# A change to a kernel

A Trainium2 kernel in raw Bass. Each change is traced through the code before it is run; then its result is given, and at the end why.

## The inputs

The reference program's inputs, by name, type and shape:

~~~text
x: float32 [2, 1024, 640]
ctx_768: float32 [2, 2048, 384]
L0_xattn_Wq: float32 [640, 640]
L0_xattn_Wk: float32 [384, 640]
L0_xattn_Wv: float32 [384, 640]
L0_xattn_Wq_ca: float32 [4, 640]
L0_xattn_Wk_ca: float32 [384, 640]
L0_xattn_Wv_ca: float32 [384, 640]
L0_xattn_Wout: float32 [640, 640]
L0_xattn_b_out: float32 [640]
~~~

## The kernel

This version passes the check below. Parts that the changes do not touch are left out, as marked.

~~~python
from contextlib import ExitStack
from dataclasses import dataclass
from typing import Callable
import concourse.bass as bass
from concourse import mybir
import numpy as np
F32 = mybir.dt.float32
F32R = mybir.dt.float32r
ALU = mybir.AluOpType
ACT = mybir.ActivationFunctionType
AX = mybir.AxisListType.X
P = 128
B, SQ, HID = 2, 1024, 640
SKV, CD, NT = 2048, 384, 4
SK = SKV - NT
NH = 8
D = HID // NH
SCALE = float(D) ** -0.5
MC, KC = HID // P, CD // P
HT = NH * NT
K3 = 3 * HT
CH = 512
HALF = HID // 2
KT = SKV // P
LASTK = SK - (KT - 1) * P
ST = SQ // P
G = B * NH
DA = D + 1
LO_A = P - D
LO_B = D - LO_A
SHIFT = D + LO_B
RING = 5
MAX_FROM = 6
PB = 4
PF = 3
NA = 3
MXN = ST * SKV // CH
STEPS = MXN + 1
PHASE = 512
FIRST_PIECES = (2, 3, 2, 3, 3, 2, 3, 3, 2, 3, 3, 3)
EARLY = 4
POOL_T = (4, 9, 14)
SPLIT_AT = 1
SLOTS = (1, 0, 2, 3)
FOLD_AT = {0: (0, 1, 2), 1: (3, 4, 5), 2: (6, 7), 3: (8, 9)}
GROUPS_AT = {("q", 1): (0, 1, 2, 3, 4), ("k", 2): (0, 2, 4), ("v", 2): (1, 4, 7), ("k", 3): (1,)}
def gather_index():
    return np.linspace(0, CD - 1, SQ).astype(np.int64)
def token_row(h):
    return 32 * (h % 4) + 16 * (h // 4)
def quarter(h):
    return slice(32 * (h % 4), 32 * (h % 4 + 1))
def products(a, b):
    return ((a[0], b[0]), (a[0], b[1]), (a[1], b[0]))
# ... lines 55 to 61 left out
class Scope:
    def __init__(self, nc, stack, sems):
        self.nc, self.stack, self.sems = nc, stack, sems
    def sb(self, name, shape, dt=F32):
        return self.stack.enter_context(self.nc.sbuf_tensor(name, shape, dt))
    def place_before(self, name, shape, dt=F32):
        with self.nc.sbuf_tensor(name, shape, dt) as t:
            return t
    def place_row(self, *tensors):
        with ExitStack() as row:
            return [row.enter_context(self.nc.sbuf_tensor(*t)) for t in tensors]
    def align(self, name):
        free = -(-self.nc.sbuf_base // 32) * 32
        if free % PHASE:
            self.sb(name, [P, (PHASE - free % PHASE) // 4])
    def psum(self, name, shape, dt=F32):
        return self.stack.enter_context(self.nc.psum_tensor(name, shape, dt))
    def sem(self, name):
        return self.sems.enter_context(self.nc.semaphore(name))
class Heads:
    def __init__(self, s, spare, spare2, b1, eye, mrow):
        sb, sem = s.sb, s.sem
        self.a = [sb(f"a{r}", [P, SKV + SQ], F32R) for r in range(2)]
        self.b = [sb("b0", [P, SKV + SQ], F32R), b1]
        self.v_s = [self.value_pair(s, 0)]
        self.one = sb("one", [P, 1])
        self.mpart = sb("mpart", [P, 2, ST, SKV // CH])
        self.mtop = sb("mtop", [P, 2, ST])
        self.mneg = sb("mneg", [P, 2, ST], F32R)
        self.eye, self.mrow = eye, mrow
        self.qk_in = [sem(f"at_qk_in{r}") for r in range(NA)]
        self.qkb_in = [sem(f"at_qkb_in{p}") for p in range(2)]
        self.neg_in = [sem(f"at_neg_in{p}") for p in range(2)]
        self.v_in = [sem(f"at_v_in{p}") for p in range(2)]
        self.one_done, self.kb_ones = sem("at_one"), sem("at_kb_ones")
        self.mx_full, self.mx_done = sem("at_mx_full"), sem("at_mx_done")
        self.mtop_done, self.neg_done, self.eye_done = sem("at_mtop"), sem("at_neg"), sem("at_eye")
        self.o_raw = [spare2[0:DA, 0:SQ], spare[0:DA, 0:SQ]]
        self.den = [None, sb("den1", [P, ST])]
        self.rden = [None, sb("rden1", [P, ST])]
        self.rbc = spare[0:D, SQ:2 * SQ]
        self.o_act = sem("at_o_act")
        self.den_in = [sem(f"at_den_in{p}") for p in range(2)]
        self.rden_done = [sem(f"at_rden{p}") for p in range(2)]
        self.rden_out, self.rbc_in, self.norm_done = sem("at_rden_out"), sem("at_rbc_in"), sem("at_norm")
        self.hs_out = [sem(f"at_hs_out{p}") for p in range(2)]
        self.s_full, self.e_done, self.ph_done = sem("at_s_full"), sem("at_exp"), sem("at_ph")
        self.pv_done = sem("at_pv")
    @staticmethod
    def value_pair(s, p):
        return s.sb(f"v{p}", [P, 2, KT, DA], F32R)
    def second(self, s):
        s.align("small_pad")
        self.a.append(s.sb("a2", [P, SKV + SQ], F32R))
        self.v_s.append(self.value_pair(s, 1))
        self.den[0], self.rden[0] = s.sb("den0", [P, ST]), s.sb("rden0", [P, ST])
    def keys_a(self, g):
        return self.a[g % NA][:, 0:SKV]
    def queries_a(self, g):
        return self.a[g % NA][:, SKV:SKV + SQ]
    def keys_b(self, g):
        return self.b[g % 2][:, 0:SKV]
    def queries_b(self, g):
        return self.b[g % 2][:, SKV:SKV + SQ]
    def fill_ones(self, pool, p):
        pool.memset(self.keys_b(p)[3 * 32:SHIFT + 1, :].bitcast(F32), 1.0).then_inc(self.kb_ones, 1)
    def load_a(self, sp, scratch, g):
        r = lambda off, n: bass.ds(g * D + off, n)
        f = lambda x: x.bitcast(F32)
        qa, ka = self.queries_a(g), self.keys_a(g)
        for dst, src in (
            (f(qa[0:D, :]), scratch["qh"][r(0, D), :]),
            (f(qa[D:P, :]), scratch["qh"][r(0, LO_A), :]),
            (f(ka[0:D, :]), scratch["kh"][r(0, D), :]),
            (f(ka[D:P, :]), scratch["kl"][r(0, LO_A), :]),
        ):
            sp.dma_start(dst, src).then_inc(self.qk_in[g % NA], 16)
    def load_b(self, sp, scratch, g):
        r = lambda off, n: bass.ds(g * D + off, n)
        f = lambda x: x.bitcast(F32)
        qb, kb = self.queries_b(g), self.keys_b(g)
        for dst, src in (
            (f(qb[0:D, :]), scratch["ql"][r(0, D), :]),
            (f(qb[D:SHIFT, :]), scratch["qh"][r(LO_A, LO_B), :]),
            (f(kb[0:D, :]), scratch["kh"][r(0, D), :]),
            (f(kb[D:SHIFT, :]), scratch["kl"][r(LO_A, LO_B), :]),
        ):
            sp.dma_start(dst, src).then_inc(self.qkb_in[g % 2], 16)
    def load_v(self, sp, scratch, g):
        for i, src in enumerate((scratch["vh"], scratch["vl"])):
            sp.dma_start(self.v_s[g % 2][:, i].rearrange("p t d -> p (t d)").bitcast(F32), src[g, :, :]).then_inc(self.v_in[g % 2], 16)
    def a_loaded(self, pe, g):
        pe.wait_ge(self.qk_in[g % NA], (g // NA + 1) * 64)
    def shift(self, sp, g):
        p = g % 2
        sp.wait_ge(self.mx_done, (g + 1) * STEPS)
        sp.dma_start(self.queries_b(g)[SHIFT:SHIFT + 1, :].rearrange("o (t q) -> o t q", q=P).bitcast(F32),
                     self.mrow[:, p, :].bitcast(F32)).then_inc(self.neg_in[p], 16)
# ... lines 160 to 177 left out
    def max_piece(self, dve, mx_ps, g, k):
        n = g * STEPS + k
        at = mx_ps[n % 2]
        dve.wait_ge(self.mx_full, n + 1)
        if k < MXN:
            qt, c = divmod(k, SKV // CH)
            w = min(CH, SK - c * CH)
            dve.tensor_reduce(self.mpart[:, g % 2, qt, c:c + 1], at[:, 0:w], AX, ALU.max).then_inc(self.mx_done, 1)
        else:
            dve.tensor_copy(self.mrow[:, g % 2, :], at[0:ST, 0:P]).then_inc(self.mx_done, 1)
    def top(self, dve, g):
        p = g % 2
        dve.wait_ge(self.mx_done, g * STEPS + MXN)
        dve.tensor_reduce(self.mtop[:, p, :], self.mpart[:, p], AX, ALU.max).then_inc(self.mtop_done, 1)
        dve.wait_ge(self.mtop_done, g + 1)
        dve.tensor_scalar(self.mneg[:, p, :], self.mtop[:, p, :], -1.0, None, ALU.mult).then_inc(self.neg_done, 1)
        dve.wait_ge(self.neg_done, g + 1)
    def invert(self, dve, g):
        p = g % 2
        dve.wait_ge(self.den_in[p], (g // 2 + 1) * 16)
        dve.reciprocal(self.rden[p][:], self.den[p][:]).then_inc(self.rden_done[p], 1)
# ... lines 199 to 211 left out
    def normalise(self, pool, g):
        p = g % 2
        pool.wait_ge(self.rbc_in, (g + 1) * 16)
        pool.tensor_tensor(self.o_raw[p][0:D, :], self.o_raw[p][0:D, :], self.rbc[:], ALU.mult
                           ).then_inc(self.norm_done, 1)
        pool.wait_ge(self.norm_done, g + 1)
    def put(self, eng, scratch, g):
        p = g % 2
        eng.wait_ge(self.norm_done, g + 1)
        eng.dma_start(scratch["hs"][g * D:(g + 1) * D, :], self.o_raw[p][0:D, :]).then_inc(self.hs_out[p], 16)
def project(nc, outer, kept, w, d, scratch):
    NS = SKV // CH
    NQ = SQ // CH
    with ExitStack() as stack:
# ... lines 226 to 261 left out
        def with_maxima(some, c):
            for i, job in enumerate(some):
                jobs.append(job)
                if i in GROUPS_AT.get((job[0], c), ()):
                    top, kc, u = maxima.pop(0)
                    jobs.extend(("m", u, (4 * top + r, kc, u)) for r in range(4))
# ... lines 268 to 274 left out
        NJ = len(jobs)
# ... lines 276 to 280 left out
        def read_ctx(c):
            return last["v", c] + 1 + NJ if c >= 0 else last["v", c + NS] + 1
        def read_x(c):
            return last["u", c] + 1 + NJ if c >= 0 else last["u", c + NQ] + 1
        NSP, NR = len(split_jobs), len(ring_jobs)
# ... lines 286 to 288 left out
        def gpsimd(pool):
            pool.sem_inc(ctx_lo, 3)
            pool.sem_inc(x_lo, 1)
            for b in range(B):
                for c in range(NS):
                    if b == 0 and c == 1:
                        pool.wait_ge(w_in[3], 16)
                    if b == 0 and c == 2:
                        pool.wait_ge(ctx0_lo, KC)
                    pool.wait_ge(ctx_lo, b * NS + c + 1)
                    if b or c:
                        pool.dma_start(ctx_f[c % 2][:], ctxT[:, b:b + 1, :, c * CH:(c + 1) * CH]
                                       ).then_inc(ctx_in[c % 2], 16)
                    if c < NQ and (b or c):
                        q = c
                        if b == 0:
                            pool.wait_ge(full, last["v", 0] + 1 + NJ)
                        pool.wait_ge(x_lo, b * NQ + q + 1)
                        pool.dma_start(x_f[:], xT[:, bass.ds(b, 1), :, q * CH:(q + 1) * CH]
                                       ).then_inc(x_in, 16)
                    if b == 0 and c == 0:
                        pool.wait_ge(wk_lo, KC)
                        pool.wait_ge(w_lo, 2)
                        pool.memset(v_t[:, 0, :, :, :, D:DA], 1.0).then_inc(v_ones, 1)
                        pool.wait_ge(v_ones, 1)
                        pool.memset(v_t[:, 1, :, :, :, D:DA], 0.0).then_inc(v_ones, 1)
                    if b == 0 and c == 1:
                        pool.wait_ge(w_lo, 3)
                        pool.dma_start(ca_raw[:].rearrange("p (b n) -> p b n", b=B),
                                       d["ca_rows"].rearrange("b k n -> k b n")).then_inc(ca_in, 16)
            pool.wait_ge(ca1_done, NH)
            pool.wait_ge(top_done, 2 * B)
            shift_tokens(pool, kept, ca1, B - 1)
        def sync(sp):
            for k in range(KC):
                sp.dma_start(stages[0][1][:, k, :], d["wk"][k * P:(k + 1) * P, :]).then_inc(wk_in[k], 16)
            for n, (name, stage) in list(enumerate(stages))[1:]:
                sp.dma_start(stage, d[name].rearrange("(m p) n -> p m n", p=P)).then_inc(w_in[n], 16)
                if name == "wqca":
                    sp.dma_start(marks[:], d["marks"]).then_inc(marks_in, 16)
                    sp.dma_start(x_f[:], xT[:, 0:1, :, 0:CH]).then_inc(x0_in, 16)
            for b in range(B):
                nr = ns = 0
                for n, (kind, c, m) in enumerate(jobs):
                    if (b, kind, c, m) == (B - 1, "k", NQ, 0):
                        sp.wait_ge(full, b * NJ + read_x(NQ - 1))
                        sp.wait_ge(x_lo, B * NQ + 1)
                        sp.dma_start(kept["wqT"][:], d["wqT"].rearrange("(m p) n -> p m n", p=P)
                                     ).then_inc(kept["wqT_in"], 16)
                        x1 = d["x_ones"].rearrange("b (t p) (h d) -> b p t h d", p=P, d=DA)[B - 1]
                        for t in range(ST):
                            sp.dma_start(kept["xn1"][:, t], x1[:, t]).then_inc(kept["xn1_in"][t // 2], 16)
                        for name in ("wkca", "caT", "mask", "wvca"):
                            sp.dma_start(kept[name], d[name].rearrange("(m p) n -> p m n", p=P)
                                         ).then_inc(kept["small_in"], 16)
                    if kind in "kq":
                        hi, lo = ring[nr % RING]
                        to = scratch["kh"], scratch["kl"]
                        if kind == "q":
                            to = scratch["qh"], scratch["ql"]
                        at = (bass.ds(b * HID + m * P, P), slice(c * CH, (c + 1) * CH))
                        sp.wait_ge(hi_done, b * NSP + ns + 1)
                        sp.dma_start(to[0][at], hi[:].bitcast(F32)).then_inc(ring_out[nr % RING], 16)
                        sp.wait_ge(done, b * NJ + n + 1 + 8)
                        sp.dma_start(to[1][at], lo[:].bitcast(F32)).then_inc(ring_out[nr % RING], 16)
                        nr += 1
                    if kind in "kquv":
                        ns += 1
                    if kind == "v" and m[0] == CH // P - 1:
                        u = m[1]
                        if (b, c, u) == (0, 0, 0):
                            sp.wait_ge(v_ones, 2)
                        sp.wait_ge(done, b * NJ + n + 1 + 8)
                        some, at = bass.ds(b * NH + u * NH // 2, NH // 2), c * CH // P * DA
                        for i, to in enumerate((scratch["vh"], scratch["vl"])):
                            sp.dma_start(to[some, :, at:at + CH // P * DA].rearrange("h p n -> p h n"),
                                         v_t[:, i, u].rearrange("p h t d -> p h (t d)")
                                         ).then_inc(v_out[u], 16)
# ... lines 367 to 371 left out
            def split_ctx(b, c):
                act.wait_ge(ctx_in[c % 2], (b * (NS // 2) + c // 2 + c % 2) * 16)
                act.wait_ge(full, b * NJ + read_ctx(c - 2))
                act.activation(ctx_s[c % 2][0][:], ctx_f[c % 2][:, 0], ACT.Copy).then_inc(ctx_hi, 1)
            def split_x(b, q):
                if b or q:
                    act.wait_ge(x_in, (b * NQ + q) * 16)
                else:
                    act.wait_ge(x0_in, 16)
                act.wait_ge(full, b * NJ + read_x(q - 1))
                act.activation(x_s[0][:], x_f[:, 0], ACT.Copy).then_inc(x_hi, 1)
            def split_ca():
                act.wait_ge(ca_in, 16)
                act.activation(ca[:], ca_raw[:], ACT.Identity, scale=marks[:, 3:4]).then_inc(ca_hi, 1)
            def spread_ca(h):
                if h == 0:
                    act.wait_ge(ca_lo, 1)
                spread_tokens(act, kept, ca1, B - 1, h).then_inc(ca1_done, 1)
# ... lines 390 to 394 left out
            def split_w(n):
                name, stage = stages[n]
                act.wait_ge(w_in[n], 16)
                act.activation(w[name][0][:], stage, ACT.Copy).then_inc(w_hi, 1)
# ... lines 399 to 443 left out
        def vector(dve):
            def split_ctx(b, c):
                dve.wait_ge(ctx_hi, b * NS + c)
                hi, lo = ctx_s[c % 2]
                dve.tensor_tensor(lo[:], ctx_f[c % 2][:, 0], hi[:].bitcast(F32), ALU.subtract).then_inc(ctx_lo, 1)
            def split_x(b, q):
                dve.wait_ge(x_hi, b * NQ + q + 1)
                hi, lo = x_s
                dve.tensor_tensor(lo[:], x_f[:, 0], hi[:].bitcast(F32), ALU.subtract).then_inc(x_lo, 1)
            def split_ca():
                dve.wait_ge(ca_hi, 1)
                dve.scalar_tensor_tensor(out=ca[:], in0=ca_raw[:], scalar=marks[:, 4:5],
                                         in1=ca[:].bitcast(F32), op0=ALU.mult, op1=ALU.add).then_inc(ca_lo, 1)
            def negate_top(b):
                dve.wait_ge(done, b * NJ + last_m + 1 + 8)
                dve.tensor_reduce(top[:], part[:], AX, ALU.max).then_inc(top_done, 1)
                dve.wait_ge(top_done, b * 2 + 1)
                dve.tensor_scalar(kept["ntop"][:, b, :], top[:], -1.0, None, ALU.mult).then_inc(top_done, 1)
                dve.wait_ge(top_done, b * 2 + 2)
# ... lines 463 to 471 left out
            def split_w(n):
                name, stage = stages[n]
                dve.wait_ge(w_hi, n)
                dve.tensor_tensor(w[name][1][:], stage, w[name][0][:].bitcast(F32),
                                  ALU.subtract).then_inc(w_lo, 1)
# ... lines 477 to 479 left out
            for b in range(B):
                nr = ns = 0
                for n, (kind, c, m) in enumerate(jobs):
# ... lines 483 to 516 left out
                    else:
                        hi, lo = ring[nr % RING]
                        dve.tensor_tensor(lo[:], bank[:], hi[:].bitcast(F32), ALU.subtract).then_inc(done, 1)
                        nr += 1
                    ns += 1
        def tensor(pe):
            def first_keys():
                for k in range(KC):
                    for i, (a, y) in enumerate(products(w["wk"], ctx_s[0])):
# ... lines 526 to 532 left out
                        for m in range(MC):
                            mm = pe.matmul(banks[m][:], a[:, k, m * P:(m + 1) * P], y[:, k, :],
                                           start=k == 0 and i == 0, stop=k == KC - 1 and i == 2)
                            if k == KC - 1 and i == 2:
                                mm.then_inc(full, 1)
            pe.sem_inc(done, 8)
            pe.sem_inc(full, NJ)
            for b in range(B):
                for n, (kind, c, m) in enumerate(jobs):
# ... lines 542 to 565 left out
                    for k in range(nk):
# ... lines 567 to 581 left out
                        for i, (a, y) in enumerate(pairs):
                            mm = pe.matmul(to, a, y, start=k == 0 and i == 0, stop=k == nk - 1 and i == 2)
                    mm.then_inc(full, 1)
        def written(eng):
            eng.wait_ge(full, (B + 1) * NJ)
            for i in range(RING):
                eng.wait_ge(ring_out[i], 32 + B * NR // RING * 32)
            for i in range(2):
                eng.wait_ge(v_out[i], B * NS * 32)
        def evicted(pe, left):
            pe.wait_ge(done, B * NJ + 8 - left)
        return Stage(sync, gpsimd, scalar, vector, tensor), written, evicted
def spread_tokens(act, kept, to, b, h):
    at = (b * 2 + h // 4) * CD
    return act.activation(to[:, h * CD:(h + 1) * CD], kept["ca"][:, at:at + CD].bitcast(F32), ACT.Copy,
                          scale=kept["marks"][:, 5 + h % 4:6 + h % 4])
def shift_tokens(eng, kept, ca, b):
    for h in range(NH):
        r = token_row(h) + 3 * NT
        row = ca[r:r + 1, h * CD:(h + 1) * CD].rearrange("o (p c) -> o p c", c=KC)
        eng.dma_start(row.bitcast(F32), kept["ntop"][:, b, h * KC:(h + 1) * KC].bitcast(F32)
                      ).then_inc(kept["ntop_in"][b][h], 16)
def tokens(nc, outer, kept, at, written, evicted, d, scratch):
    with ExitStack() as stack:
# ... lines 606 to 626 left out
        s_ps = [s.psum(f"s_ps{i}", [P, 2, CH]) for i in range(2)]
# ... lines 628 to 646 left out
        for c in range(KC):
            q = np.flatnonzero(idx // P == c)
            lo, hi = int(q[0]), int(q[-1]) + 1
            cuts = [lo, CH, hi] if lo < CH < hi else [lo, hi]
            spans += [(c, a, z) for a, z in zip(cuts, cuts[1:])]
        order = (1, 0)
        heads = [(b, h) for b in order for h in range(NH)]
        rows = lambda a: a.rearrange("(m p) n -> p m n", p=P)
        def maxima(k):
            k -= MAX_FROM * pairs
            return [k] if 0 <= k < STEPS else []
        def folded(n):
            return 4 * (n + 1) + (n >= NH) + 5 * (n > NH)
        def sync(sp):
            xv = d["x_ones"].rearrange("b (t p) (h d) -> b p t h d", p=P, d=DA)
            def values(b):
                for t in range(ST):
                    sp.dma_start(xn[b][:, t], xv[b, :, t]).then_inc(xn_in[b][t // 2], 16)
            written(sp)
            sp.dma_start(kept["wk2"][:], d["wk2_frame"]).then_inc(wk2_in, 16)
            sp.dma_start(eye_f[:], d["eye"]).then_inc(eye_in, 16)
            sp.wait_ge(wk2_full, 1)
            sp.dma_start(wout[:], rows(d["wout"])).then_inc(wout_in, 16)
            at.load_a(sp, scratch, 0)
            values(0)
            sp.wait_ge(kept["ca_lo"], 1)
            sp.dma_start(onehot_f, d["onehot"]).then_inc(oh_in, 16)
            sp.wait_ge(at.kb_ones, 1)
            at.load_b(sp, scratch, 0)
            at.load_v(sp, scratch, 0)
            at.load_a(sp, scratch, 1)
            sp.wait_ge(ca0_done, NH)
            shift_tokens(sp, kept, ca[0], 0)
            at.shift(sp, 0)
        def gpsimd(pool):
            written(pool)
            at.fill_ones(pool, 0)
            pool.wait_ge(at.kb_ones, 1)
            pool.memset(at.one[:], 1.0).then_inc(at.one_done, 1)
            pool.wait_ge(at.one_done, 1)
            pool.wait_ge(eye_in, 16)
            pool.tensor_tensor(at.eye[:], eye_f[:], at.one[:].to_broadcast([P, P]), ALU.mult).then_inc(at.eye_done, 1)
            pool.wait_ge(oh_in, 16)
            pool.tensor_tensor(onehot[:], onehot_f, at.one[:].to_broadcast([P, SQ]), ALU.mult).then_inc(oh_done, 1)
        def scalar(act):
            def raw_out(n):
                act.wait_ge(pv_done, (n + 1) * pairs)
                if n >= 2:
                    act.wait_ge(t_full, n - 1)
                act.activation(raw[n % 2][:], acc_ps[n % 2], ACT.Copy).then_inc(raw_done, 1)
            def exp2(i):
                b = order[i]
                act.wait_ge(d2_done, i + 1)
                act.activation(s2[:, b], s2[:, b], ACT.Exp, scale=SCALE).then_inc(e2_done, 1)
            def vw_out(k):
                b, u = divmod(k, 2)
                act.wait_ge(vw_full, k + 1)
                act.activation(kept["vw"][:, b, u * HALF:(u + 1) * HALF], f_ps[u][0:K3, 0:HALF],
                               ACT.Copy).then_inc(vw_hi, 1)
            def copy_gathered(i):
                b = order[i]
                act.wait_ge(g_full, i + 1)
                act.activation(kept["p2g"][:, b, :], s_ps[b][0:K3].rearrange("p u n -> p (u n)"),
                               ACT.Copy).then_inc(g_done, 1)
# ... lines 711 to 734 left out
            def chained(ins):
                steps[0] += 1
                ins.then_inc(step, 1)
                dve.wait_ge(step, steps[0])
            def fold(n):
                b, h = heads[n]
                dve.wait_ge(t_full, n + 1)
                chained(dve.reciprocal(rden[:, n % 2, :], t_ps[n % 2][:, :, HT]))
                for c in range(KC):
                    r = rden[:, n % 2, c:c + 1]
                    if h == 0:
                        chained(dve.tensor_scalar(s2[:, b, c, :], t_ps[n % 2][:, c, 0:HT], r, None, ALU.mult))
                    else:
                        chained(dve.scalar_tensor_tensor(out=s2[:, b, c, :], in0=t_ps[n % 2][:, c, 0:HT], scalar=r,
                                                         in1=s2[:, b, c, :], op0=ALU.mult, op1=ALU.add))
            def center(b):
                v = s2[:, b].rearrange("p c (h t) -> p (c h) t", t=NT)
                chained(dve.tensor_reduce(t2[:, b, :], v, AX, ALU.max))
                dve.tensor_tensor(v, v, t2[:, b, :, None].to_broadcast([P, KC * NH, NT]),
                                  ALU.subtract).then_inc(d2_done, 1)
            def weigh(i, b):
                v = s2[:, b].rearrange("p c (h t) -> p (c h) t", t=NT)
                dve.wait_ge(e2_done, i + 1)
                chained(dve.tensor_reduce(t2[:, b, :], v, AX, ALU.add))
                chained(dve.reciprocal(r2[:, b, :], t2[:, b, :]))
                by = r2[:, b, :].rearrange("p (c h) -> p c h", c=KC)[:, :, :, None].to_broadcast([P, KC, NH, NT])
                w = s2[:, b].rearrange("p c (h t) -> p c h t", t=NT)
                chained(dve.tensor_tensor(w, w, by, ALU.mult))
                for r in range(2):
                    chained(dve.tensor_copy(p2[:, b, :, r], w))
                dve.tensor_tensor(p2[:, b, :, 2], w, p2[:, b, :, 0].bitcast(F32), ALU.subtract).then_inc(p2_done, 1)
            def low_vw(k):
                b, u = divmod(k, 2)
                dve.wait_ge(vw_hi, k + 1)
                to = kept["vw"][HT:2 * HT, b, u * HALF:(u + 1) * HALF]
                dve.tensor_tensor(to, f_ps[u][HT:2 * HT, 0:HALF], to.bitcast(F32),
                                  ALU.subtract).then_inc(vw_done, 1)
# ... lines 772 to 808 left out
        def tensor(pe):
            def fold_tokens(group):
                if group == 0:
                    pe.wait_ge(kept["small_in"], 64)
                i, m = divmod(group, MC)
                wt = (wkca, wvca)[i]
                for c in range(KC):
                    mm = pe.matmul(f_ps[i][:, m * B * NT:(m + 1) * B * NT], wt[:, c, m * P:(m + 1) * P],
                                   caT[:, c, :], start=c == 0, stop=c == KC - 1)
                if m == MC - 1:
                    mm.then_inc(tok_full, 1)
            def fold_keys():
                pe.wait_ge(wqT_in, 16)
                pe.wait_ge(bd_done, 4 * B)
                for h in range(NH):
                    for m in range(MC):
                        mm = pe.matmul(f_ps[0][0:D, h * B * HT:(h + 1) * B * HT], wqT[:, m, h * D:(h + 1) * D],
                                       bd[0][:, m].rearrange("p b h t -> p (b h t)"),
                                       start=m == 0, stop=m == MC - 1)
                mm.then_inc(wk2_full, 1)
            def fold_values(b, u):
                pe.wait_ge(wout_in, 16)
                if b:
                    pe.wait_ge(vw_done, u + 1)
                for m in range(MC):
                    own = bd[1][:, m, b].rearrange("p r h t -> p (r h t)")
                    mm = pe.matmul(f_ps[u][0:K3, 0:HALF], own,
                                   wout[:, m, u * HALF:(u + 1) * HALF], start=m == 0, stop=m == MC - 1)
                mm.then_inc(vw_full, 1)
            def gather(i):
                b = order[i]
                pe.wait_ge(p2_done, i + 1)
                pe.wait_ge(e_done, total - 1 + (b == (total - 1) % 2))
                for c, a, z in spans:
                    mm = pe.matmul(s_ps[b][0:K3, a // CH, a % CH:a % CH + z - a],
                                   p2[:, b, c].rearrange("p r h t -> p (r h t)"),
                                   onehot[:, a:z], start=True, stop=True)
                mm.then_inc(g_full, 1)
            def scores(k):
                n, j = divmod(k, pairs)
                b, h = heads[n]
                if j == 0:
                    pe.wait_ge(ntop_in[b][h], 16)
                if k < 2:
                    evicted(pe, 4 - 2 * k)
                else:
                    pe.wait_ge(e_done, k - 1)
                for t in range(2):
                    st = 2 * j + t
                    mm = pe.matmul(s_ps[k % 2][:, t, 0:CD],
                                   kept["u"][:, b * SQ + st * P:b * SQ + (st + 1) * P],
                                   ca[b][:, h * CD:(h + 1) * CD], start=True, stop=True)
                mm.then_inc(s_full, 1)
            def token_scores(n):
                b, h = heads[n]
                if n == 0:
                    pe.wait_ge(wk2_done, B)
                pe.wait_ge(raw_done, n + 1)
                for c in range(KC):
                    mm = pe.matmul(t_ps[n % 2][:, c, :], raw[n % 2][:, c * P:(c + 1) * P],
                                   kept["wk2"][:, b, h, :], start=True, stop=True)
                mm.then_inc(t_full, 1)
            total = len(heads) * pairs
            scores(0)
            for k in range(total):
# ... lines 874 to 885 left out
                for t in range(2):
                    mm = pe.matmul(acc_ps[n % 2], xn[b][:, 2 * j + t, h, :], p1[k % 3][:, t, :],
                                   start=j == 0 and t == 0, stop=j == pairs - 1 and t == 1)
                mm.then_inc(pv_done, 1)
                for m in maxima(k):
                    if m == 0:
# ... lines 892 to 908 left out
        def folded_values(pe):
            pe.wait_ge(vw_done, 2 * B)
        def gathered(eng, n):
            eng.wait_ge(g_done, n)
        return Stage(sync, gpsimd, scalar, vector, tensor), folded_values, gathered
def pieces(n):
    if n < KT - EARLY:
        return [(1, k) for k in range(sum(FIRST_PIECES[:n]), sum(FIRST_PIECES[:n + 1]))]
    g, t = divmod(n + EARLY, KT)
    each = MXN // KT
    rows = [None, (g, MXN)] if t == 0 and g < G else []
    return rows + ([(g + 1, each * t + k) for k in range(each)] if g + 1 < G else [])
def attend(nc, outer, kept, at, wout, folded_values, gathered, d, scratch):
    assert sum(FIRST_PIECES) == MXN and len(FIRST_PIECES) == KT - EARLY
    with ExitStack() as stack:
        s = Scope(nc, stack, outer.sems)
        at.second(s)
        v_s, o_raw = at.v_s, at.o_raw
        wout_f = kept["ca_f"][:].rearrange("p (m n) -> p m n", m=MC)
        prob = kept["probs"]
        s.align("v1_pad")
        prob_hi = s.sb("prob_hi", [P, PB, SQ], F32R)
        prob_lo = s.sb("prob_lo", [P, PB, SQ], F32R)
        at.prob_hi = prob_hi
        ph, pl = [prob_hi[:, i] for i in range(PB)], [prob_lo[:, i] for i in range(PB)]
        wide = [s.psum(f"at_ps{i}", [P, 2, CH]) for i in range(4)]
        s_ps = [wide[i][:].rearrange("p u n -> p (u n)") for i in (0, 2)]
        mx_ps = [wide[1][:, i] for i in range(2)]
        o_ps = wide[3][0:DA].rearrange("p u n -> p (u n)")
        at.wide = wide
        s_full, e_done, ph_done, pv_done = at.s_full, at.e_done, at.ph_done, at.pv_done
        pl_dve, pl_pool = s.sem("at_pl_dve"), s.sem("at_pl_pool")
        wout_in, wout_hi, wout_lo = s.sem("at_wout_in"), s.sem("at_wout_hi"), s.sem("at_wout_lo")
        N = G * KT
        keys = lambda n: P if n % KT < KT - 1 else LASTK
        on_pool = [n % KT in POOL_T and n < N - KT for n in range(N)]
        def wait_low(eng, n):
            if on_pool[n]:
                eng.wait_ge(pl_pool, on_pool[:n + 1].count(True))
            else:
                eng.wait_ge(pl_dve, on_pool[:n + 1].count(False))
        def make_low(eng, n, sem):
            r = keys(n)
            eng.wait_ge(e_done, n + 1)
            eng.tensor_tensor(pl[n % PB][0:r, :], prob[n % PF][0:r, :], ph[n % PB][0:r, :].bitcast(F32),
                              ALU.subtract).then_inc(sem, 1)
        def sync(sp, prefetch):
            gathered(sp, B)
            sp.wait_ge(at.kb_ones, 2)
            at.load_b(sp, scratch, 1)
            at.load_a(sp, scratch, 2)
            at.load_v(sp, scratch, 1)
            sp.dma_start(wout_f, d["wout"].rearrange("(m p) n -> p m n", p=P)).then_inc(wout_in, 16)
            at.shift(sp, 1)
            for g in range(1, G):
                sp.wait_ge(s_full, g * KT)
                if g + 2 < G:
                    at.load_a(sp, scratch, g + 2)
                else:
                    prefetch(sp, g + 2 - G)
                if g + 1 < G:
                    at.load_b(sp, scratch, g + 1)
                at.spread(sp, scratch, g - 1)
                if g + 1 < G:
                    sp.wait_ge(pv_done, g * KT)
                    at.load_v(sp, scratch, g + 1)
                at.put(sp, scratch, g - 1)
                if g + 1 < G:
                    at.shift(sp, g + 1)
        def gpsimd(pool):
            def split_wout(k):
                m, low = divmod(k, 2)
                hi, lo = wout
                if low:
                    pool.wait_ge(wout_hi, m + 1)
                    pool.tensor_tensor(lo[:, m, :], wout_f[:, m, :], hi[:, m, :].bitcast(F32),
                                       ALU.subtract).then_inc(wout_lo, 1)
                else:
                    pool.wait_ge(wout_in, 16)
                    pool.tensor_tensor(hi[:, m, :], wout_f[:, m, :], at.one[:].to_broadcast([P, HID]),
                                       ALU.mult).then_inc(wout_hi, 1)
            gathered(pool, B)
            at.fill_ones(pool, 1)
            pool.wait_ge(at.kb_ones, 2)
            for n in range(N):
                g, t = divmod(n, KT)
                if n + 1 < N and on_pool[n + 1]:
                    make_low(pool, n + 1, pl_pool)
                if t == 6 and 1 <= g <= 2 * MC:
                    split_wout(g - 1)
                if t == 11 and g:
                    at.normalise(pool, g - 1)
            pool.wait_ge(wout_lo, MC)
        def scalar(act):
            def exp(n, between=lambda: None):
                r = keys(n)
                act.wait_ge(s_full, n + 1)
                if n >= PB:
                    act.wait_ge(pv_done, n + 1 - PB)
                act.activation(ph[n % PB][0:r, :], s_ps[n % 2][0:r, :], ACT.Exp, scale=SCALE
                               ).then_inc(ph_done, 1)
                between()
                if n >= PF:
                    wait_low(act, n - PF)
                act.activation(prob[n % PF][0:r, :], s_ps[n % 2][0:r, :], ACT.Exp, scale=SCALE
                               ).then_inc(e_done, 1)
            def take(g):
                act.wait_ge(pv_done, (g + 1) * KT)
                if g >= 2:
                    act.wait_ge(at.hs_out[g % 2], 16 * (g // 2))
                act.activation(o_raw[g % 2][:], o_ps, ACT.Copy).then_inc(at.o_act, 1)
            exp(0)
            exp(1)
# ... lines 1022 to 1028 left out
        def vector(dve, early_split):
            def split(n):
                if n < N and not on_pool[n]:
                    make_low(dve, n, pl_dve)
            split(0)
            for n in range(N):
                g, t = divmod(n, KT)
                todo = [piece for piece in pieces(n) if piece]
                first = SPLIT_AT if todo and todo[0][1] < MXN else 0
                for h, k in todo[:first]:
                    at.max_piece(dve, mx_ps, h, k)
                split(n + 1)
                for h, k in todo[first:]:
                    at.max_piece(dve, mx_ps, h, k)
                if todo and todo[-1][1] == MXN - 1:
# ... lines 1044 to 1047 left out
                    early_split(dve, t)
        def tensor(pe):
            def scores(n, between):
                g, t = divmod(n, KT)
                r = keys(n)
                if t == 0:
                    at.a_loaded(pe, g)
                    pe.wait_ge(at.qkb_in[g % 2], (g // 2 + 1) * 64)
                    pe.wait_ge(at.neg_in[g % 2], (g // 2 + 1) * 16)
                if n >= 2:
                    pe.wait_ge(e_done, n - 1)
                for a, y, first in ((at.keys_a(g), at.queries_a(g), True), (at.keys_b(g), at.queries_b(g), False)):
                    rows = P if first else SHIFT + 1
                    for u in range(2):
                        mm = pe.matmul(s_ps[n % 2][0:r, u * CH:(u + 1) * CH], a[0:rows, t * P:t * P + r],
                                       y[0:rows, u * CH:(u + 1) * CH], start=first, stop=not first)
                    if first:
                        between()
                mm.then_inc(s_full, 1)
            def values(n, between):
                g, t = divmod(n, KT)
                r = keys(n)
                if t == 0:
                    pe.wait_ge(at.v_in[g % 2], (g // 2 + 1) * 32)
                    if g:
                        pe.wait_ge(at.o_act, g)
                pe.wait_ge(ph_done, n + 1)
                hi, lo = v_s[g % 2][:, 0], v_s[g % 2][:, 1]
                for m, (a, y) in enumerate(((hi, ph), (lo, ph), (hi, pl))):
                    if y is pl:
                        wait_low(pe, n)
                    for u in range(2):
                        mm = pe.matmul(o_ps[:, u * CH:(u + 1) * CH], a[0:r, t, :],
                                       y[n % PB][0:r, u * CH:(u + 1) * CH],
                                       start=t == 0 and m == 0, stop=t == KT - 1 and m == 2)
                    if m < 2:
                        between()
                mm.then_inc(pv_done, 1)
            pe.wait_ge(at.kb_ones, 1)
            folded_values(pe)
            scores(0, lambda: None)
            gathered(pe, 1)
            scores(1, lambda: None)
            gathered(pe, B)
            for n in range(N):
                todo = pieces(n)
                def between():
                    piece = todo.pop(0) if todo else None
                    if piece:
                        at.score_piece(pe, mx_ps, *piece)
                if n == 0:
                    between()
                    between()
                if n + 2 < N:
                    scores(n + 2, between)
                values(n, between)
                while todo:
                    between()
        return Stage(sync, gpsimd, scalar, vector, tensor)
def output(nc, outer, kept, at, wout, d, scratch, out):
    with ExitStack() as stack:
        s = Scope(nc, stack, outer.sems)
        bias = kept["u_flat"][:, 0:HID]
        x_t = [kept["u_flat"][:, (1 + i) * HID:(2 + i) * HID] for i in range(2)]
        o_t = [a[:, 0:HID] for a in kept["probs"]]
        NO, NU, TU, NT_OUT = len(o_t), B * SQ // CH, CH // P, B * ST
        unit = lambda a: a[:, 0:MC * CH].rearrange("p (m n) -> p m n", m=MC)
        values = lambda p: at.v_s[p][:].rearrange("p i t d -> p (i t d)")
        whole = [unit(a) for a in (at.a[1], at.b[0], at.a[0], values(1))]
        high = [unit(a) for a in (at.a[2], values(0), at.b[1], at.prob_hi[:].rearrange("p i n -> p (i n)"))]
        hs_v = scratch["hs"].rearrange("(b m p) q -> b p m q", m=MC, p=P)
        halves = SQ // CH
        N, LAST = G * KT, NT_OUT - 1
        bias_in = s.sem("o_bias_in")
        hs_in = [s.sem(f"o_hs_in{i}") for i in range(NU)]
        x_in = [s.sem(f"o_x_in{p}") for p in range(2)]
        hi, lo = [s.sem(f"o_hi{i}") for i in range(NU)], [s.sem(f"o_lo{i}") for i in range(NU)]
        xb, full, done = s.sem("o_xb"), s.sem("o_full"), s.sem("o_done")
        o_out = [s.sem(f"o_out{i}") for i in range(NO)]
        def load_unit(sp, i):
            b, q = divmod(i, halves)
            sp.dma_start(whole[i].bitcast(F32), hs_v[b, :, :, q * CH:(q + 1) * CH]).then_inc(hs_in[i], 16)
        def load_x(eng, n):
            b, t = divmod(n, ST)
            eng.dma_start(x_t[n % 2], d["x"][b, t * P:(t + 1) * P, :]).then_inc(x_in[n % 2], 16)
        def prefetch(sp, i):
            if i == 0:
                for p in range(2):
                    sp.wait_ge(at.hs_out[p], 16 * NH // 2)
            load_unit(sp, i)
            if i == 0:
                sp.dma_start(bias, d["bias"].to_broadcast([P, HID])).then_inc(bias_in, 16)
                for n in range(2):
                    load_x(sp, n)
        def high_part(dve, i, m):
            if m == 0:
                dve.wait_ge(hs_in[i], 16)
            dve.tensor_copy(high[i][:, m], whole[i][:, m].bitcast(F32)).then_inc(hi[i], 1)
        def low_part(dve, i, m):
            dve.wait_ge(hi[i], m + 1)
            dve.tensor_tensor(whole[i][:, m], whole[i][:, m].bitcast(F32), high[i][:, m].bitcast(F32),
                              ALU.subtract).then_inc(lo[i], 1)
        def early_split(dve, t):
            first = KT - 2 * MC
            if t == first:
                dve.wait_ge(at.s_full, (G - 1) * KT)
            if t == first + MC:
                dve.wait_ge(at.pv_done, (G - 1) * KT)
            if t >= first:
                i, m = divmod(t - first, MC)
                high_part(dve, i, m)
                low_part(dve, i, m)
        def sync(sp):
            at.spread(sp, scratch, G - 1)
            at.put(sp, scratch, G - 1)
            for p in range(2):
                sp.wait_ge(at.hs_out[p], 16 * G // 2)
            sp.wait_ge(at.s_full, N)
            load_unit(sp, 2)
            sp.wait_ge(at.pv_done, N)
            load_unit(sp, 3)
        def gpsimd(pool):
            def add_bias(n):
                pool.wait_ge(x_in[n % 2], (n // 2 + 1) * 16)
                pool.tensor_tensor(x_t[n % 2], x_t[n % 2], bias, ALU.add).then_inc(xb, 1)
            pool.wait_ge(bias_in, 16)
            pool.wait_ge(lo[1], MC)
            for n in range(2):
                add_bias(n)
            at.normalise(pool, G - 1)
            for n in range(2, NT_OUT):
                add_bias(n)
        def scalar(act):
            for n in range(NT_OUT):
                act.wait_ge(done, n + 1)
                rows, cols = slice(n * P, (n + 1) * P), slice(0, HALF if n == LAST else HID)
                act.dma_start(out[rows, cols], o_t[n % NO][:, cols]).then_inc(o_out[n % NO], 16)
                if n + 2 < NT_OUT:
                    load_x(act, n + 2)
                i = {TU: 2, TU + 2: 3}.get(n)
                if i:
                    act.wait_ge(hs_in[i], 16)
                    if i == NU - 1:
                        act.wait_ge(at.pv_done, N)
                    act.activation(high[i], whole[i].bitcast(F32), ACT.Copy).then_inc(hi[i], MC)
            act.wait_ge(done, NT_OUT + 1)
            act.dma_start(out[LAST * P:(LAST + 1) * P, HALF:HID], o_t[LAST % NO][:, HALF:HID]
# ... lines 1195 to 1218 left out
        def tensor(pe):
            for n in range(NT_OUT):
# ... lines 1221 to 1231 left out
                if t == 0:
                    pe.wait_ge(lo[i], MC)
                    pe.wait_ge(hi[i], MC)
                tokens_of = slice(t * P, (t + 1) * P)
                for us in ((0, 1),) if n < LAST else ((0,), (1,)):
# ... lines 1237 to 1241 left out
                    for u in us:
                        mm = pe.matmul(ps[:, u, 0:HALF], kept["p2g"][:, b, q * P:(q + 1) * P],
                                       kept["vw"][:, b, u * HALF:(u + 1) * HALF], start=False, stop=True)
                    mm.then_inc(full, 1)
        return Stage(sync, gpsimd, scalar, vector, tensor), prefetch, early_split
def program(nc, d, out):
    dram = lambda name, shape: nc.dram_tensor(name, shape, F32, kind="Internal").ap()
# ... lines 1249 to 1312 left out
        at = Heads(s, x_flat, x_hi_flat, b1, eye, mrow)
# ... lines 1314 to 1319 left out
            def _(sp):
                projecting.sync(sp)
                asking.sync(sp)
                attending.sync(sp, prefetch)
                ending.sync(sp)
            @block.gpsimd
            def _(pool):
                projecting.gpsimd(pool)
                asking.gpsimd(pool)
                attending.gpsimd(pool)
                ending.gpsimd(pool)
            @block.scalar
            def _(act):
                projecting.scalar(act)
                asking.scalar(act)
                attending.scalar(act)
                ending.scalar(act)
            @block.vector
            def _(dve):
                projecting.vector(dve)
                asking.vector(dve)
                attending.vector(dve, early_split)
                ending.vector(dve)
            @block.tensor
            def _(pe):
                projecting.tensor(pe)
                asking.tensor(pe)
                attending.tensor(pe)
                ending.tensor(pe)
# ... lines 1349 to 1379 left out
def kernel(x, ctx_768, L0_xattn_Wq, L0_xattn_Wk, L0_xattn_Wv, L0_xattn_Wq_ca, L0_xattn_Wk_ca,
# ... lines 1381 to 1387 left out
    for name, v in layouts(*a).items():
        arrays[f"in_{name}"] = np.ascontiguousarray(v)
        d[name] = nc.dram_tensor(f"in_{name}", v.shape, mybir.dt.from_np(v.dtype), kind="ExternalInput").ap()
    out = nc.dram_tensor("out", (B, SQ, HID), F32, kind="ExternalOutput").ap()
# ... lines 1392 to 1395 left out
~~~

## The check

Each version is built for the chip and then run in the instruction-level simulator with its race detector on. The run must end, and the outputs must be finite and agree with the reference within bounds. A version can fail by a data race, a semaphore race, a deadlock, NaN or inf, wrong values, a read of memory that it has not written, or a refusal by the build. The simulator fills memory that was never written with NaN and refuses most reads of bytes that still belong to an earlier tile.

## Change 1, to the kernel above

~~~diff
--- before.py
+++ after.py
@@ -83,7 +83,8 @@
         sb, sem = s.sb, s.sem
         self.a = [sb(f"a{r}", [P, SKV + SQ], F32R) for r in range(2)]
         self.b = [sb("b0", [P, SKV + SQ], F32R), b1]
-        self.v_s = [self.value_pair(s, 0)]
+        self.v_flat, self.v_s = [], []
+        self.value_pair(s, 0)
         self.one = sb("one", [P, 1])
         self.mpart = sb("mpart", [P, 2, ST, SKV // CH])
         self.mtop = sb("mtop", [P, 2, ST])
@@ -107,13 +108,14 @@
         self.hs_out = [sem(f"at_hs_out{p}") for p in range(2)]
         self.s_full, self.e_done, self.ph_done = sem("at_s_full"), sem("at_exp"), sem("at_ph")
         self.pv_done = sem("at_pv")
-    @staticmethod
-    def value_pair(s, p):
-        return s.sb(f"v{p}", [P, 2, KT, DA], F32R)
+    def value_pair(self, s, p):
+        n = 2 * KT * DA
+        self.v_flat.append(s.sb(f"v{p}", [P, n + P - DA], F32R))
+        self.v_s.append(self.v_flat[p][:, 0:n].rearrange("p (i t d) -> p i t d", i=2, t=KT))
     def second(self, s):
         s.align("small_pad")
         self.a.append(s.sb("a2", [P, SKV + SQ], F32R))
-        self.v_s.append(self.value_pair(s, 1))
+        self.value_pair(s, 1)
         self.den[0], self.rden[0] = s.sb("den0", [P, ST]), s.sb("rden0", [P, ST])
     def keys_a(self, g):
         return self.a[g % NA][:, 0:SKV]
@@ -124,7 +126,11 @@
     def queries_b(self, g):
         return self.b[g % 2][:, SKV:SKV + SQ]
     def fill_ones(self, pool, p):
-        pool.memset(self.keys_b(p)[3 * 32:SHIFT + 1, :].bitcast(F32), 1.0).then_inc(self.kb_ones, 1)
+        pool.memset(self.keys_b(p)[3 * 32:P, :].bitcast(F32), 1.0).then_inc(self.kb_ones, 1)
+        pool.wait_ge(self.kb_ones, 3 * p + 1)
+        pool.memset(self.queries_b(p)[3 * 32:P, :].bitcast(F32), 0.0).then_inc(self.kb_ones, 1)
+        pool.wait_ge(self.kb_ones, 3 * p + 2)
+        pool.memset(self.v_flat[p][:, 2 * KT * DA:].bitcast(F32), 0.0).then_inc(self.kb_ones, 1)
     def load_a(self, sp, scratch, g):
         r = lambda off, n: bass.ds(g * D + off, n)
         f = lambda x: x.bitcast(F32)
@@ -671,7 +677,7 @@
             values(0)
             sp.wait_ge(kept["ca_lo"], 1)
             sp.dma_start(onehot_f, d["onehot"]).then_inc(oh_in, 16)
-            sp.wait_ge(at.kb_ones, 1)
+            sp.wait_ge(at.kb_ones, 3)
             at.load_b(sp, scratch, 0)
             at.load_v(sp, scratch, 0)
             at.load_a(sp, scratch, 1)
@@ -681,7 +687,7 @@
         def gpsimd(pool):
             written(pool)
             at.fill_ones(pool, 0)
-            pool.wait_ge(at.kb_ones, 1)
+            pool.wait_ge(at.kb_ones, 3)
             pool.memset(at.one[:], 1.0).then_inc(at.one_done, 1)
             pool.wait_ge(at.one_done, 1)
             pool.wait_ge(eye_in, 16)
@@ -923,7 +929,7 @@
     with ExitStack() as stack:
         s = Scope(nc, stack, outer.sems)
         at.second(s)
-        v_s, o_raw = at.v_s, at.o_raw
+        o_raw = at.o_raw
         wout_f = kept["ca_f"][:].rearrange("p (m n) -> p m n", m=MC)
         prob = kept["probs"]
         s.align("v1_pad")
@@ -954,7 +960,7 @@
                               ALU.subtract).then_inc(sem, 1)
         def sync(sp, prefetch):
             gathered(sp, B)
-            sp.wait_ge(at.kb_ones, 2)
+            sp.wait_ge(at.kb_ones, 6)
             at.load_b(sp, scratch, 1)
             at.load_a(sp, scratch, 2)
             at.load_v(sp, scratch, 1)
@@ -989,7 +995,7 @@
                                        ALU.mult).then_inc(wout_hi, 1)
             gathered(pool, B)
             at.fill_ones(pool, 1)
-            pool.wait_ge(at.kb_ones, 2)
+            pool.wait_ge(at.kb_ones, 6)
             for n in range(N):
                 g, t = divmod(n, KT)
                 if n + 1 < N and on_pool[n + 1]:
@@ -1057,10 +1063,9 @@
                 if n >= 2:
                     pe.wait_ge(e_done, n - 1)
                 for a, y, first in ((at.keys_a(g), at.queries_a(g), True), (at.keys_b(g), at.queries_b(g), False)):
-                    rows = P if first else SHIFT + 1
                     for u in range(2):
-                        mm = pe.matmul(s_ps[n % 2][0:r, u * CH:(u + 1) * CH], a[0:rows, t * P:t * P + r],
-                                       y[0:rows, u * CH:(u + 1) * CH], start=first, stop=not first)
+                        mm = pe.matmul(s_ps[n % 2][0:r, u * CH:(u + 1) * CH], a[:, t * P:t * P + r],
+                                       y[:, u * CH:(u + 1) * CH], start=first, stop=not first)
                     if first:
                         between()
                 mm.then_inc(s_full, 1)
@@ -1072,18 +1077,18 @@
                     if g:
                         pe.wait_ge(at.o_act, g)
                 pe.wait_ge(ph_done, n + 1)
-                hi, lo = v_s[g % 2][:, 0], v_s[g % 2][:, 1]
-                for m, (a, y) in enumerate(((hi, ph), (lo, ph), (hi, pl))):
+                at_hi, at_lo = t * DA, (KT + t) * DA
+                for m, (a, y) in enumerate(((at_hi, ph), (at_lo, ph), (at_hi, pl))):
                     if y is pl:
                         wait_low(pe, n)
                     for u in range(2):
-                        mm = pe.matmul(o_ps[:, u * CH:(u + 1) * CH], a[0:r, t, :],
+                        mm = pe.matmul(wide[3][:, u], at.v_flat[g % 2][0:r, a:a + P],
                                        y[n % PB][0:r, u * CH:(u + 1) * CH],
                                        start=t == 0 and m == 0, stop=t == KT - 1 and m == 2)
                     if m < 2:
                         between()
                 mm.then_inc(pv_done, 1)
-            pe.wait_ge(at.kb_ones, 1)
+            pe.wait_ge(at.kb_ones, 3)
             folded_values(pe)
             scores(0, lambda: None)
             gathered(pe, 1)
@@ -1112,7 +1117,7 @@
         o_t = [a[:, 0:HID] for a in kept["probs"]]
         NO, NU, TU, NT_OUT = len(o_t), B * SQ // CH, CH // P, B * ST
         unit = lambda a: a[:, 0:MC * CH].rearrange("p (m n) -> p m n", m=MC)
-        values = lambda p: at.v_s[p][:].rearrange("p i t d -> p (i t d)")
+        values = lambda p: at.v_flat[p]
         whole = [unit(a) for a in (at.a[1], at.b[0], at.a[0], values(1))]
         high = [unit(a) for a in (at.a[2], values(0), at.b[1], at.prob_hi[:].rearrange("p i n -> p (i n)"))]
         hs_v = scratch["hs"].rearrange("(b m p) q -> b p m q", m=MC, p=P)
~~~

### Trace

1. The hunks in diff order.
 - `Heads.__init__`: `self.v_flat, self.v_s = [], []`, then `self.value_pair(s, 0)`; buffer v0.
 - `value_pair`: allocates `[P, n + P - DA]` and makes `v_s` a view of its first n columns. `second` does the same for v1.
 - `fill_ones`: three memsets instead of one: keys_b rows 96 to 127, queries_b rows 96 to 127, and the tail of `v_flat`; `kb_ones` rises by three per call.
 - asking `sync` and `gpsimd`: waits on `kb_ones` go from 1 to 3.
 - `attend`: local `v_s` goes; sync and gpsimd waits go from 2 to 6.
 - `scores`: the second product contracts over 128 rows instead of 113.
 - `values`: the stationary operand is a 128-column window of `v_flat`, and the output is `wide[3][:, u]`, 128 partitions. The first PE wait goes from 1 to 3.
 - `output`: `values(p)` returns `at.v_flat[p]`.

2. Sizes. D = 640 // 8 = 80, DA = 81, KT = 16, SK = 2044, LASTK = 2044 - 1920 = 124. LO_A = 48, LO_B = 32, SHIFT = 112. In `value_pair`, n = 2 * 16 * 81 = 2592, and the allocation is 2592 + 47 = 2639 fp32 per partition. Growth is 188 bytes for each of two buffers. Surrounding allocations are partly left out, so the total cannot be formed; the growth is small, and `s.align` rounds to 512 bytes twice after v0.

3. Does any window run out of the buffer? `at_hi, at_lo = t * DA, (KT + t) * DA`. At t = 0: 0 to 128 and 1296 to 1424. At t = 7: 567 to 695 and 1863 to 1991. At t = 15: 1215 to 1343 and 2511 to 2639. The last ends exactly on 2639. The first 81 columns of each window are `[:, 0, t, :]` or `[:, 1, t, :]`, because the view is `p (i t d)` with strides 1296, 81, 1. The old operand is therefore the window's head, and output partitions 0 to 80 get the same sums.

4. Who wrote columns 81 to 127 of each window? For hi at t = 15, columns 1296 to 1342 are lo data. `load_v` writes both halves, and PE waits `at.v_in[g % 2], (g // 2 + 1) * 32`, which is both DMAs of 16. All 128 partitions are loaded, so `0:r` is covered. Lo at t = 15 reads 2592 to 2638, which the third memset sets to 0.0. For p = 0, PE waits `kb_ones` 3. For p = 1, PE has no direct wait on 6, but sync does `sp.wait_ge(at.kb_ones, 6)` before `load_v(sp, scratch, 1)`, and PE waits v_in[1]. The chain pool, sync, DMA, PE orders it.

5. Is the tail disturbed later? `load_v` writes only `v_s`, columns 0 to 2591, so the zeros persist for every g. Output's `unit` takes columns 0 to 2559 of `v_flat`; 2560 fits. Its first write to values(0) in `early_split` waits `at.pv_done, (G - 1) * KT` = 240, after g = 14, the last user of v0. values(1) is loaded after `pv_done` reaches N. The wider reads stay inside the same buffer and finish under the same counts.

6. Are the `kb_ones` counts exact? Call p = 0: first memset makes 1, wait 3*0+1 = 1; second makes 2, wait 2; third makes 3; then the caller waits 3. Call p = 1: 4, wait 4; 5, wait 5; 6, then wait 6. No increment is early: each is issued only after the one before has been seen, so no threshold can be met by a different set of memsets. All these waits depend on pool alone, which sits behind `written` or `gathered` as before; no cycle appears.

7. Second score product, rows 113 to 127. Keys there are 1.0 and queries 0.0, so each adds 0 and no NaN arises. Row 112: keys 1.0, query from `shift`. Rows 96 to 111 are overwritten by `load_b` (destinations 0:80 and 80:112). Does a memset land after the DMA? `load_b(sp, scratch, 0)` follows `sp.wait_ge(at.kb_ones, 3)`, and the pair for b1 follows the wait on 6. `shift` of row 112 comes later still on the same queue of code: `at.shift(sp, 0)` after 3, `at.shift(sp, 1)` after 6. For g = 2, b0 is reloaded only in rows 0 to 112, so rows 113 to 127 keep 1.0 and 0.0 through g = 15. `prefetch` with i = 1 overwrites b0 at g = 15 behind `s_full` 240, after g = 14's reads.

8. PE ordering for the new rows: PE waits `kb_ones` 3 before scores(0). For g = 1 it waits `qkb_in[1]` 64, whose DMAs followed 6. The left-out `score_piece` could read b, but an unseen read is not a fault; rows it read before were loaded under waits not altered.

9. Do earlier tenants of these bytes still read them? queries_b(0) is now written by pool after `written`, where sync's write came also after wk2_full and ca_lo. The placements inside `program` are left out. keys_b(0), in the same tensor, was already memset behind `written`, and `at.one`, next to the tail of v0, likewise. For b1, pool writes after `gathered(pool, B)`; PE issues the last gather after the asking stage's score work, and p2_done places the folds before it. No printed line shows a remaining reader; the placement itself stays unseen.

10. PSUM. `wide[3][:, u]` is [128, 512] fp32, one 2 KiB bank. Per the Trainium skill's PSUM page, `first_mm` clears the bank over the quadrants written; four now instead of three. The extra quadrant belongs to wide[3] only: s_ps uses wide 0 and 2, mx_ps wide 1. Start is given once per u at t = 0, m = 0, and the later five-per-bank style products accumulate.

11. Correction to step 10: per bank there are 3 products for each of 16 t values, 48 in all, one with start and one with stop. The conclusion stands. `take` reads `o_ps`, partitions 0 to 80, after `pv_done`; PE's next start waits `o_act` g. Partitions 81 to 127 hold finite unused sums. The earlier tenants of this bank are behind `folded_values` and `gathered(pe, B)`, and the PSUM rule is by bank and quadrant, so wider partitions add no new pairing on quadrants 0 to 2; quadrant 3 readers of the token stage precede the gather through p2_done or e_done.

12. Operand legality. Stationary is r by 128 and moving r by 512, within 128×128 and 128×512. Offsets of 81 fp32 are 4-byte aligned. The memsets start at partition 96 with 32 partitions, in SBUF, on pool. The new memsets bitcast to F32 as the kept keys fill does. `wide` is defined before `values` in `attend`; printed uses of `v_s` inside `attend` are all replaced. `unit(a)` slices a tensor, as it does for at.a.

13. Weighing. The riskiest new access is lo at t = 15 reading 2592 to 2638, closed by the tail memset and the waits on 3 and 6. Next is the early memset of queries_b over placements that are not shown, together with the small space growth. No printed line leads to a failure, so the forecast is that the version should pass.

Verdict before the run: it passes the check (chance of passing: 80 in 100).

### Result

The version passed the check. It also gave the right result on a Trainium2 chip.

## Why change 1 passed

A near version failed with a data race:

~~~text
RaceCondition: Serialization hazard (Pool instruction with Q7 core 0 writing SBUF partitions 96-111 then Pool instruction with Q7 core 6 writing SBUF partitions 96-111): the earlier instruction is Pool instruction #27 and engine Pool is only synchronized with Pool instructions through #6 when the current instruction issues; two Q7 cores both reading, or both writing, the same 16 SBUF partitions at the same time can corrupt data and hang the Pool engine (seen on trn2 hardware). Make the Pool engine wait for the earlier instruction's completion before it issues the current one.
Earlier instruction:
[cut]
~~~

From that version to this one:

~~~diff
--- before.py
+++ after.py
@@ -128,5 +128,7 @@
     def fill_ones(self, pool, p):
         pool.memset(self.keys_b(p)[3 * 32:P, :].bitcast(F32), 1.0).then_inc(self.kb_ones, 1)
+        pool.wait_ge(self.kb_ones, 3 * p + 1)
         pool.memset(self.queries_b(p)[3 * 32:P, :].bitcast(F32), 0.0).then_inc(self.kb_ones, 1)
+        pool.wait_ge(self.kb_ones, 3 * p + 2)
         pool.memset(self.v_flat[p][:, 2 * KT * DA:].bitcast(F32), 0.0).then_inc(self.kb_ones, 1)
     def load_a(self, sp, scratch, g):
~~~

The easiest place to break was inside `fill_ones`, where three `pool.memset` calls follow each other. The first two, on `self.keys_b(p)[3 * 32:P, :]` and `self.queries_b(p)[3 * 32:P, :]`, start at partition 96, so Q7 core 0 writes partitions 96 to 111. The third, on `self.v_flat[p][:, 2 * KT * DA:]`, starts at partition 0 and covers 128 partitions, so core 6 writes 96 to 111.

The columns are disjoint, but the message's rule concerns two cores writing the same 16 partitions at once. The Trainium skill's GPSIMD page adds that consecutive Pool instructions are not a barrier between cores.

The near version had neither wait. Its message, core 0 then core 6 on 96 to 111, likely names the queries memset, or possibly the keys memset, against the tail memset; it does not print which. Here `pool.wait_ge(self.kb_ones, 3 * p + 2)` holds the tail memset until both earlier ones are complete. The first wait orders two memsets that share the same core map; what happens without it alone is not run.

After each call the caller waits for 3 or 6, which keeps the next Pool instruction off the tail memset. The near version's message says such overlap can corrupt data and hang Pool on trn2; that version on a chip is not run.

The trace in hindsight. The forecast was right. Step 6 decided it: it read the waits 1, 2, 3 and 4, 5, 6 correctly, but as semaphore counts, and no step asked which Q7 cores write which partitions, the risk that those waits remove. Step 12 is false: "The memsets start at partition 96 with 32 partitions" holds for two of the three; the `v_flat` tail memset starts at partition 0 with 128. Step 10's "five-per-bank" was corrected in step 11 to 48 products. Step 7's "through g = 15" is too late for b0: its last scores are those of g = 14, and `prefetch` overwrites it at g = 15, as the same step then says. Steps 2, 8 and 9 rested partly on left-out lines: space, `score_piece`, and placement in `program`. The result settles that the build fits and that these inputs give right values.

To carry over. When a change adds Pool instructions in a row, list each one's start partition and the 16 partitions each Q7 core reads or writes; where two starts differ and both read, or both write, ranges that meet, look for a Pool wait on the earlier instruction's completion or an explicit drain, even if the columns are disjoint.
